# A change to a kernel

A Trainium2 kernel in Tile. Each change is traced through the code before it is run; then its result is given, and at the end why.

## The inputs

The reference program's inputs, by name, type and shape:

~~~text
x: float32 [4, 512, 256]
ctx_1024: float32 [4, 1601, 256]
L0_xattn_gamma_media: float32 [256]
L0_xattn_beta_media: float32 [256]
L0_xattn_gamma_lat: float32 [256]
L0_xattn_beta_lat: float32 [256]
L0_xattn_Wq: float32 [256, 1024]
L0_xattn_bq: float32 [1024]
L0_xattn_Wkv: float32 [256, 2048]
L0_xattn_bkv: float32 [2048]
L0_xattn_Wo: float32 [1024, 256]
L0_xattn_bo: float32 [256]
L0_ffn_w_router: float32 [256, 8]
L0_ffn_w1: float32 [8, 256, 1024]
L0_ffn_w2: float32 [8, 1024, 256]
L0_ffn_bias: float32 [1, 1, 256]
L1_xattn_Wq: float32 [256, 256]
L1_xattn_Wk: float32 [256, 256]
L1_xattn_Wv: float32 [256, 256]
L1_ffn_W1: float32 [8, 256, 1024]
L1_ffn_b1: float32 [8, 1024]
L1_ffn_W2: float32 [8, 1024, 256]
L1_ffn_b2: float32 [8, 256]
L1_ffn_Wr: float32 [256, 8]
L1_ffn_br: float32 [8]
~~~

## The kernel

This version passes the check below. Parts that the changes do not touch are left out, as marked.

~~~python
from contextlib import ExitStack, contextmanager
import concourse.bass as bass
import concourse.tile as tile
from concourse import mybir
from concourse._compat import with_exitstack
from concourse.masks import make_identity
F32 = mybir.dt.float32
I32 = mybir.dt.int32
AF = mybir.ActivationFunctionType
ALU = mybir.AluOpType
AX = mybir.AxisListType
PSUM = bass.MemoryType.PSUM
DRAM = bass.MemoryType.DRAM
P = 128
B, S, D = 4, 512, 256
M = 1601
NT = S // P
NX = B * NT
DC = D // P
# ... lines 20 to 24 left out
NM = -(-M // P)
TAIL = M - (NM - 1) * P
NB = -(-L // P)
# ... lines 28 to 30 left out
HG = P // DH1
E, FF = 8, 1024
FC = FF // P
CAP = 2 * B * S // E
SLOTS = E * CAP
HALF = CAP // 2
CT = HALF // P
NOWHERE = 65536.0
T = B * S
G = 256
GR = G // P
# ... lines 42 to 48 stand in the diff
WIDE = WB2 + FC
KV = DC * M + NM * D
assert KV >= 2 * WIDE - WB1
def rows_of(i, n, tail):
    return tail if i == n - 1 else P
@with_exitstack
def xattn_ffn_twice(ctx: ExitStack, tc: tile.TileContext, a: dict, out: bass.AP):
    nc = tc.nc
    @contextmanager
    def in_order(*engines):
        block = nc.cur_bb.bb
        start = len(block.instructions)
        yield
        assert nc.cur_bb.bb is block
        last = {}
        for k, ins in enumerate(block.instructions):
# ... lines 65 to 77 left out
    const = ctx.enter_context(tc.tile_pool(name="const", bufs=1))
    dram = ctx.enter_context(tc.tile_pool(name="dram", bufs=1, space=DRAM))
    ident = const.tile([P, P], F32, name="ident")
    make_identity(nc, ident)
# ... lines 82 to 88 left out
    def ln_moments(pool, src, n, tail=P, mv=None, some=None):
# ... lines 90 to 93 left out
        for i in some or range(n):
            r = rows_of(i, n, tail)
            st = pool.tile([P, 6], F32, tag="bnst", name="st")
            nc.vector.bn_stats(st[:r], src[:r, i, :])
            nc.vector.bn_aggr(mv[:r, i, :], st[:r])
# ... lines 99 to 107 left out
    def ln_scale(pool, mv, n, root=None):
# ... lines 109 to 111 left out
        nc.vector.tensor_tensor(t, rs, rs, ALU.mult)
        nc.vector.tensor_tensor(t, t, ve, ALU.mult)
        nc.vector.tensor_scalar(t, t, -0.5, 1.5, ALU.mult, ALU.add)
# ... lines 115 to 124 left out
    def transposed(psum, tag, dst, src, n):
        for c in range(DC):
            tp = psum.tile([P, 4, P], F32, tag=tag, name="tp")
# ... lines 128 to 136 left out
    rows_a = dram.tile([E * G, PAY], F32, name="rows_a")
# ... lines 138 to 157 left out
    before = const.tile([P, P], F32, name="before")
# ... lines 159 to 171 left out
    slot = [const.tile([P, NX], I32, name=f"slot{k}") for k in range(2)]
    wr = const.tile([P, DC, E], F32, name="wr")
    bias = const.tile([P, D], F32, name="bias")
    def route(b, rt, wide_rt, psum, tag):
# ... lines 176 to 187 left out
        def choose():
# ... lines 189 to 202 left out
            nc.vector.tensor_reduce(m, sc, AX.X, ALU.max)
            nc.vector.tensor_tensor(sc, sc, spread(m), ALU.subtract)
            nc.scalar.activation(sc, sc, AF.Exp)
            nc.vector.tensor_reduce(m, sc, AX.X, ALU.add)
            nc.vector.reciprocal(m, m)
            nc.vector.tensor_tensor(sc, sc, spread(m), ALU.mult)
            hot, chosen = [], []
            for k in range(2):
                pk, ck, hk, cand = prob[k][:, mine_b], small(f"c{k}"), wide(f"hot{k}"), wide("cand")
                nc.vector.tensor_reduce(pk, sc, AX.X, ALU.max)
                nc.vector.tensor_tensor(cand, sc, spread(pk), ALU.is_equal)
                nc.vector.scalar_tensor_tensor(cand, cand, -64.0, iota, ALU.mult, ALU.add)
                nc.vector.tensor_reduce(ck, cand, AX.X, ALU.min)
                nc.vector.tensor_tensor(hk, cand, spread(ck), ALU.is_equal)
                nc.vector.tensor_scalar(ck, ck, 64.0, None, ALU.add)
                if k == 0:
                    nc.vector.scalar_tensor_tensor(sc, hk, -4.0, sc, ALU.mult, ALU.add)
                hot.append(hk)
                chosen.append(ck)
# ... lines 222 to 236 left out
            for k in range(2):
                off, at, mine = small("off"), small("at"), wide("mine")
                nc.vector.tensor_tensor(mine, hot[k], ps, ALU.mult)
                nc.vector.tensor_reduce(off, mine, AX.X, ALU.add)
                nc.vector.scalar_tensor_tensor(at, chosen[k], float(CAP), off, ALU.mult, ALU.add)
                nc.vector.tensor_scalar(off, off, float(CAP), NOWHERE, ALU.is_ge, ALU.mult)
                nc.vector.tensor_tensor(at, at, off, ALU.add)
                nc.vector.tensor_copy(slot[k][:, mine_b], at)
        def send():
            for t in range(NT):
                for k in range(2):
                    j = b * NT + t
                    nc.gpsimd.indirect_dma_start(
                        out=slot_x[:, :],
                        out_offset=bass.IndirectOffsetOnAxis(ap=slot[k][:, j : j + 1], axis=0),
                        in_=xn[:, t, :],
                        in_offset=None,
                        bounds_check=SLOTS - 1,
                        oob_is_err=False,
                    )
        return [normalize, choose, send]
    def collect(b):
# ... lines 259 to 265 stand in the diff
                out_offset=None,
                in_=slot_y[:, :],
                in_offset=bass.IndirectOffsetOnAxis(ap=slot[k][:, j : j + 1], axis=0),
                bounds_check=SLOTS - 1,
                oob_is_err=False,
            )
            got.append(g)
        return got, [lambda t=t, k=k: one_of(t, k) for t in range(NT) for k in range(2)]
    def add_collected(b, got, tiles=range(NT)):
        for t in tiles:
            for k in range(2):
                j = b * NT + t
                xs = x[b][:, t, :]
                nc.vector.scalar_tensor_tensor(
                    xs, got[2 * t + k], prob[k][:, j : j + 1], xs, ALU.mult, ALU.add
                )
    lane_i = brief.tile([P, 1], I32, name="lane_i")
    nc.gpsimd.iota(lane_i, pattern=[[0, 1]], base=0, channel_multiplier=1)
    lane = const.tile([P, 1], F32, name="lane")
    nc.vector.tensor_copy(lane, lane_i)
    number_i = brief.tile([P, NG], I32, name="number_i")
    nc.gpsimd.iota(number_i, pattern=[[1, NG]], base=0, channel_multiplier=0)
    number = const.tile([P, NG], F32, name="number")
    nc.vector.tensor_copy(number, number_i)
    brief_of.close()
    full = const.tile([P, T // G], F32, name="full")
    nc.vector.tensor_scalar(full, number[:, : T // G], float(G), None, ALU.mult)
    notafter = const.tile([P, E, E], F32, name="notafter")
    for e in range(E):
        nc.vector.memset(notafter[:, e, :], 0.0)
        nc.vector.memset(notafter[:, e, : e + 1], 1.0)
# ... lines 297 to 299 left out
    place_a = [const.tile([P, NX], I32, name=f"place_a{k}") for k in range(2)]
    place_b = [const.tile([P, NX], I32, name=f"place_b{k}") for k in range(2)]
# ... lines 302 to 310 left out
    def clear_rows(empty):
        for rows in (rows_a, rows_b):
            n = rows.shape[0]
            for i in range(0, n, 4 * P):
                some = rows[i : min(i + 4 * P, n), :]
                tc.keep_in_program_order(
                    nc.sync.dma_start(
                        some.rearrange("(p r) d -> p r d", p=P),
                        empty.unsqueeze(1).to_broadcast([P, some.shape[0] // P, PAY]),
                    )
                )
                yield
    def route2(b, two, psum, tag, first=0, n=NT):
        xb = x[b][:, first : first + n, :]
        pay = two.tile([P, n, PAY], F32, tag="pay", name="pay")
        mv = ln_moments(two, xb, n)
        root = ln_root(two, mv, n)
        yield
# ... lines 329 to 345 left out
        ps = psum.tile([P, n, E], F32, tag=tag, name="ps_l2")
# ... lines 347 to 361 left out
        lg, wb, keep, rest = wide("lg"), wide("wb"), wide("keep"), wide("rest")
# ... lines 363 to 395 left out
        ps = psum.tile([P, n, E], F32, tag=tag, name="ps_c2")
# ... lines 397 to 405 left out
        for k in range(2):
            off, place, at, out_of = small("off2"), wide("place"), small("at2"), small("out_of")
# ... lines 408 to 427 left out
        tp = psum.tile([P, 4, P], F32, tag=tag, name="tp_w")
# ... lines 429 to 445 left out
        for rows, at in ((rows_a, place_a), (rows_b, place_b))[b == B - 1 :]:
            for k in range(2):
                for t in range(n):
                    j = b * NT + first + t
                    nc.gpsimd.indirect_dma_start(
# ... lines 451 to 453 left out
                        in_offset=None,
# ... lines 455 to 458 left out
    with ExitStack() as st:
        w = st.enter_context(tc.tile_pool(name="a_w", bufs=1, side="right"))
        gone = st.enter_context(tc.tile_pool(name="a_gone", bufs=1, side="right"))
        rt = st.enter_context(tc.tile_pool(name="a_rt", bufs=1, side="right"))
        one = st.enter_context(tc.tile_pool(name="a_one", bufs=1))
        two = st.enter_context(tc.tile_pool(name="a_two", bufs=2))
        ps_s = st.enter_context(tc.tile_pool(name="a_ps_s", bufs=1, space=PSUM))
        ps_t = st.enter_context(tc.tile_pool(name="a_ps_t", bufs=2, space=PSUM))
        ps_o = st.enter_context(tc.tile_pool(name="a_ps_o", bufs=1, space=PSUM))
# ... lines 468 to 479 left out
        def load_ctx(b):
            t = gone.tile([P, NM, D], F32, tag="ctx", name="ctx_b")
            full = (NM - 1) * P
# ... lines 483 to 518 left out
        def keys_input(b, ctx_b):
            state = {}
# ... lines 521 to 524 left out
            def latents():
                state["lat"] = lat = gone.tile([P, NT, D], F32, tag="lat", name="lat")
# ... lines 527 to 534 left out
            def group(src, n0, n, col, gb, tail, total):
                for c in range(DC):
                    tp = ps_t.tile([P, 4, P], F32, tag="t", name="tp")
                    width = 0
# ... lines 539 to 545 left out
                    at = col
                    while at < col + width:
# ... lines 548 to 550 left out
                        of = flat[:, at - col : at - col + m]
                        if m <= 32:
                            to = kvin[:, c, c0, k, :m]
                        else:
                            to = kvin[:, c, c0 : c0 + m // 32, k, :]
                            of = of.rearrange("p (c i) -> p c i", i=32)
                        if c:
                            nc.scalar.activation(
# ... lines 559 to 562 left out
                                bias=gb[:, 1, c : c + 1],
# ... lines 564 to 571 left out
            def first(n0):
# ... lines 573 to 576 left out
                for i in range(n):
                    r = rows_of(n0 + i, NM, TAIL)
                    st = two.tile([P, 6], F32, tag="bnst", name="st")
# ... lines 580 to 584 left out
                for i in range(n):
                    r = rows_of(n0 + i, NM, TAIL)
                    of = ctx_b[:r, n0 + i, :]
# ... lines 588 to 590 left out
            if b == 0:
                steps = [latents, latents_again, lambda: group(state["lat"], 0, NT, 0, gbl, P, NT)]
# ... lines 593 to 607 left out
        def queries_keys(h):
# ... lines 609 to 624 left out
            def keys(k):
# ... lines 626 to 635 left out
                to = kT.rearrange("p (k j) -> p k j", k=4)
# ... lines 637 to 749 left out
        tiles = {}
# ... lines 751 to 755 left out
        for n in range(n_steps + 4):
# ... lines 757 to 787 left out
            if 1 <= n <= n_steps:
                p = (n - 1) // 2
                if n % 2:
                    tiles[p] = two.tile([P, NB, 2 * P], F32, tag="pT", name="pT")
# ... lines 792 to 797 left out
                    tiles[n // 2, "of"] = (inv, h, b, t // 2)
# ... lines 799 to 803 left out
            if 0 <= p < n_steps // 2:
                if part == 0:
                    tiles["ps"] = ps_o.tile([P, 2 * P], F32, tag="o", name="ps_o")
# ... lines 807 to 810 left out
                            tiles["ps"],
                            tiles[p],
                            v_of[part],
                            tiles[p, "of"][1],
# ... lines 815 to 822 left out
            if pieces and part == 1:
                tiles["oT"] = oT = two.tile([P, 2 * P], F32, tag="oT", name="oT")
                nc.scalar.copy(oT, tiles["ps"])
# ... lines 826 to 828 left out
    gat = ctx.enter_context(tc.tile_pool(name="gat", bufs=2 * NT))
    kvst = ctx.enter_context(ExitStack())
    kv1 = kvst.enter_context(tc.tile_pool(name="kv1", bufs=2))
    w1p = kvst.enter_context(tc.tile_pool(name="w1p", bufs=1))
# ... lines 833 to 838 left out
    cw = w1p.tile([P, DC * (M + 3 * D)], F32, name="cw")
# ... lines 840 to 843 left out
    def keys_values(psum, tag, b, evacuate=evacuate):
# ... lines 845 to 875 left out
        steps = [lambda j0=j0: some_keys(0, j0) for j0 in range(0, M, 512)]
# ... lines 877 to 927 left out
    rest = M // 512 * 512
# ... lines 929 to 933 left out
    def maxima(u, g):
# ... lines 935 to 938 left out
        at = 0
        for t, j0, n in pieces[g]:
            q0 = f * QH + t * P
            for i in range(HG):
                rows = slice(i * DH1, (i + 1) * DH1)
# ... lines 944 to 952 left out
        for pair in range(2):
            of = pss[pair][:, :, :at].rearrange("p i (t n) -> p t i n", n=n)
# ... lines 955 to 971 left out
        ps = banks["m"].tile([P, 2, QH], F32, tag="m", name="ps_r")
# ... lines 973 to 981 left out
    with ExitStack() as st:
        two = st.enter_context(tc.tile_pool(name="b_two", bufs=2, side="right"))
        rt = st.enter_context(tc.tile_pool(name="b_rt", bufs=1, side="right"))
        ps_h = st.enter_context(tc.tile_pool(name="b_ps_h", bufs=2, space=PSUM))
        ps_y = st.enter_context(tc.tile_pool(name="b_ps_y", bufs=1, space=PSUM))
        ps_t = st.enter_context(tc.tile_pool(name="b_ps_t", bufs=1, space=PSUM))
        ps_s = st.enter_context(tc.tile_pool(name="b_ps_s", bufs=2, space=PSUM))
        banks.update(s=ps_s, m=ps_t)
# ... lines 990 to 992 left out
        def fetched(e, half):
# ... lines 994 to 1000 left out
        def turned(e, half, sx, w1, w2):
            sxT = two.tile([P, DC, HALF], F32, tag="xT", name="sxT")
            tp = ps_t.tile([P, DC, CT, P], F32, tag="m", name="tp_x")
            for c in range(DC):
                for t in range(CT):
                    nc.tensor.transpose(tp[:, c, t, :], sx[:, t, c * P : (c + 1) * P], ident)
            nc.vector.tensor_copy(sxT, tp.rearrange("p c t q -> p c (t q)"))
            return e, half, sxT, w1, w2
        def hidden(e, half, sxT, w1, w2):
            hT = two.tile([P, FC, HALF], F32, tag="hT", name="hT")
            for f0 in range(0, FC, 2):
                ps = ps_h.tile([P, 2, HALF], F32, tag="h", name="ps_h")
                for f in range(2):
                    for c in range(DC):
                        nc.tensor.matmul(
                            ps[:, f, :],
                            lhsT=w1[:, c, (f0 + f) * P : (f0 + f + 1) * P],
                            rhs=sxT[:, c, :],
                            start=c == 0,
                            stop=c == DC - 1,
                        )
                nc.scalar.activation(hT[:, f0 : f0 + 2, :], ps, AF.Gelu_apprx_tanh)
            return e, half, hT, w2
# ... lines 1024 to 1037 left out
        def all_experts(half, beside):
            here = turned(*fetched(0, half))
            last = None
            for e in range(E):
# ... lines 1042 to 1045 left out
                if e + 1 < E:
                    here = turned(*fetched(e + 1, half))
# ... lines 1048 to 1052 left out
            assert next(beside, None) is None
        empty = rt.tile([P, PAY], F32, name="empty")
        nc.gpsimd.memset(empty, 0.0)
        nc.gpsimd.memset(empty[:, D : D + 1], NOWHERE)
        def clears():
            for e in range(E):
# ... lines 1059 to 1063 left out
                yield
            yield from clear_rows(empty)
        clear = clears()
        kvs = []
        def keys_first():
            normalize()
            yield
            choose()
            send()
            yield
            *kv, steps = keys_values(ps_s, "s", 0)
            kvs.append(kv)
            for k, f in enumerate(steps):
                f()
                if k % 2:
                    yield
        normalize, choose, send = route(B - 1, rt, soon, ps_t, "m")
        all_experts(0, keys_first())
        ps = ps_t.tile([P, 2, E], F32, tag="m", name="ps_r")
# ... lines 1083 to 1085 left out
        nc.vector.tensor_scalar(odd[:, 0, :], ps[:, 0, :], float(HALF), None, ALU.is_gt)
        nc.vector.tensor_scalar(odd[:, 1, :], ps[:, 1, :], float(HALF), None, ALU.is_lt)
        odds = rt.tile([P, 1], F32, name="odds")
        nc.vector.tensor_reduce(odds, odd.rearrange("p k e -> p (k e)"), AX.X, ALU.add)
        odds_i = rt.tile([P, 1], I32, name="odds_i")
        nc.vector.tensor_copy(odds_i, odds)
        again = nc.values_load(odds_i[0:1, 0:1], min_val=0, max_val=2 * E)
        with tc.If(again > 0):
            for half in range(2):
                for e in range(E):
                    results(*hidden(*turned(*fetched(e, half))))
        got0, steps = collect(0)
        for f in steps:
            f()
        def keys_next():
            *kv, steps = keys_values(ps_s, "s", 1)
            kvs.append(kv)
            for f in steps[:6]:
                f()
            yield
            add_collected(0, got0)
            for k, f in enumerate(steps[6:]):
                f()
                if k % 3 == 2:
                    yield
            begin(0)
            for _ in queries(0, qTs[0]):
                yield
            load_queries(0)
            for g in range(len(pieces)):
                maxima(0, g)
                yield
            negated(0)
# ... lines 1119 to 1124 stand in the diff
        six = st.enter_context(tc.tile_pool(name="c_six", bufs=6))
        ps_s = st.enter_context(tc.tile_pool(name="c_ps_s", bufs=3, space=PSUM))
        ps_o = st.enter_context(tc.tile_pool(name="c_ps_o", bufs=1, space=PSUM))
        ps_m = st.enter_context(tc.tile_pool(name="c_ps_m", bufs=1, space=PSUM))
        banks.update(s=ps_s, m=ps_m)
        keyed = [one.tile([P, 2, M], F32, name=f"keyed{o}") for o in range(DC)]
        of_ones = ones[:, 0:1].to_broadcast([P, M])
        for t in keyed:
            nc.scalar.activation(t[:, 0], of_ones, AF.Copy, scale=in_row[:, 0:1])
            nc.vector.tensor_scalar(t[:, 1], of_ones, in_row[:, 0:1], None, ALU.mult)
# ... lines 1135 to 1143 left out
        sums = {}
        def weights(u, j):
            b, o, f = units[u]
            r = rows_of(j, NM, TAIL)
            ps = ps_s.tile([P, 2, 512], F32, tag="s", name="ps_w")
# ... lines 1149 to 1158 left out
            if j in (0, by_pool[0]):
                pT = two.tile([P, 2, 512], F32, tag=f"sum{k}", name=f"sum{k}")
                sums[u, k] = pT
# ... lines 1162 to 1165 left out
        def add_weights(u, j, pT):
# ... lines 1167 to 1169 left out
            r = rows_of(j, NM, TAIL)
            to = sums[u, k][:r]
            (nc.gpsimd if k else nc.vector).tensor_tensor(to, to, pT[:r], ALU.add)
        def weigh(u, j, pT, ps):
            b, o, f = units[u]
            r = rows_of(j, NM, TAIL)
            for i in range(HG):
                h = o * HG + i
                pair, s = divmod(i, 2)
                nc.tensor.matmul(
# ... lines 1180 to 1183 left out
                    stop=j == NM - 1,
                )
        def closing(u, ps):
# ... lines 1187 to 1189 left out
            yield
            ps = ps_m.tile([P, QH], F32, tag="m", name="ps_n")
            for k in range(2):
                for i in range(HG):
                    pair, s = divmod(i, 2)
                    nc.tensor.matmul(
                        ps[i * DH1 : (i + 1) * DH1, :],
                        lhsT=ones[:, :DH1],
                        rhs=sums[u, k][:, s, pair * QH : (pair + 1) * QH],
# ... lines 1199 to 1201 left out
            by = one.tile([P, QH], F32, tag="by", name="by")
            nc.scalar.copy(by, ps)
            yield
            ps = ps_m.tile([P, 2 * P + 2 * HG], F32, tag="m", name="tp_o")
            tp, tot = ps[:, : 2 * P], ps[:, 2 * P :]
            for t in range(2):
                nc.tensor.transpose(tp[:, t * P : (t + 1) * P], oT[:, t * P : (t + 1) * P], ident)
                nc.tensor.matmul(
                    tot[:, t * HG : (t + 1) * HG],
                    lhsT=by[:, t * P : (t + 1) * P],
                    rhs=ident[:, ::DH1],
# ... lines 1213 to 1217 left out
            got = one.tile([P, 2 * HG, DH1], F32, tag="got", name="got")
            nc.vector.tensor_tensor(
                got,
                tp.rearrange("p (h d) -> p h d", d=DH1),
                inv.unsqueeze(2).to_broadcast([P, 2 * HG, DH1]),
                ALU.mult,
            )
            xs = x[b][:, 2 * f : 2 * f + 2, o * P : (o + 1) * P]
            nc.vector.tensor_tensor(
                xs, xs, got.rearrange("p (t h) d -> p t (h d)", t=2), ALU.add
            )
        n_units, per_batch = len(units), 4 * NM
        at = {}
        first_weights = []
# ... lines 1232 to 1250 stand in the diff
            for k in range(count):
                put(step + k * every, lambda: next(gen, None))
        for u in range(1, n_units):
            put(NM * u - 5, lambda u=u: negated(u))
            put(NM * u - 4, lambda u=u: to_row(u))
            put(NM * u - 12, lambda u=u: load_queries(u))
        for b in range(B):
            s0 = per_batch * b
            if b:
                put(s0 - 10, lambda b=b: load_keys(b, 0))
                put(s0, lambda b=b: load_keys(b, 1))
                spread(s0 + 10, route2(b - 1, one, ps_s, "s"), 2, 24)
            if b + 1 < B:
                put(s0 + 1, lambda b=b: begin(b + 1))
                got, steps = collect(b + 1)
                for k, f in enumerate(steps):
                    put(s0 + 1 + k, f)
                for t in range(NT):
                    put(
                        s0 + 14 + 2 * t,
                        lambda b=b, got=got, t=t: add_collected(b + 1, got, (t,)),
                    )
                def later(b=b):
                    yield from queries(b + 1, qTs[b + 1])
                spread(s0 + 22, later(), 2, 5)
            if 1 <= b and b + 1 < B:
                def projected(b=b):
                    *kv, steps = keys_values(ps_s, "s", b + 1, nc.scalar.copy)
                    kvs.append(kv)
                    yield
                    for f in steps:
                        f()
# ... lines 1283 to 1288 stand in the diff
        for g in range(3):
            maxima(1, g)
        ahead = {}
        for u in range(1, n_units):
            for g in range(len(pieces)):
                step = NM * u - 6 - NM + 2 * g
                if step >= 0 or g >= 3:
                    ahead.setdefault(max(step, 0) // 2, []).append((u, g))
        held = []
        for step in range(0, NM * n_units + 10, 2):
            fresh = []
            for k in range(step, step + 2):
                u, j = divmod(k, NM)
                if u < n_units:
                    fresh.append((u, j, weights(u, j)))
                if k == step:
                    for g in ahead.pop(step // 2, ()):
                        maxima(*g)
            for h in held:
                add_weights(*h)
            for uw, jw, pT in held:
# ... lines 1310 to 1312 left out
                if jw == NM - 1:
                    ending = closing(uw, ps_of)
                    next(ending)
                    put(step + 4, lambda ending=ending: next(ending))
                    put(step + 6, lambda ending=ending: next(ending, None))
            for k in range(step, step + 2):
                for f in at.pop(k, []):
                    f()
            held = fresh
        assert not at and not ahead, (sorted(at), sorted(ahead))
    soonst.close()
    with ExitStack() as st:
        one = st.enter_context(tc.tile_pool(name="d_one", bufs=1))
# ... lines 1326 to 1354 stand in the diff
            if e < len(first_weights):
                w = first_weights[e]
            else:
                t = room(e)
                tc.keep_in_program_order(
                    nc.sync.dma_start(t, a["wall"][e * P : (e + 1) * P, :])
                )
                w = columns(t)
            def share_of(to, weights):
# ... lines 1364 to 1397 stand in the diff
            for f in range(FC):
                nc.tensor.matmul(
                    ps,
                    lhsT=hT[:, f, r * P : (r + 1) * P],
                    rhs=w(WB1 + f * D, D),
                    start=f == 0,
                    stop=f == FC - 1,
                )
            return ps
        flat_out = out.rearrange("b s d -> (b s) d")
        def add_out(y, to, n=T):
            nc.gpsimd.indirect_dma_start(
                out=flat_out[:n, :],
                out_offset=bass.IndirectOffsetOnAxis(ap=to, axis=0),
                in_=y,
                in_offset=None,
                bounds_check=n - 1,
                oob_is_err=False,
# ... lines 1416 to 1424 stand in the diff
            return t.unsqueeze(at).to_broadcast(shape)
        def table():
            ps = ps_t.tile([P, 2, E], F32, tag="t", name="ps_n")
            for k, t in enumerate((taken2, taken_a)):
                nc.tensor.matmul(ps[:, k, :], lhsT=ones, rhs=t, start=True, stop=True)
            ps_x = ps_t.tile([P, NX], F32, tag="t", name="ps_x")
# ... lines 1431 to 1500 stand in the diff
                )
                rows.append(got)
            t = room(k)
            nc.gpsimd.indirect_dma_start(
# ... lines 1505 to 1517 stand in the diff
            yield from route2(B - 1, two, ps_t, "t")
            yield from table()
# ... lines 1520 to 1562 stand in the diff
                    nc.vector.memset(acc, 0.0)
                    for r in range(GR):
                        j = b * NT + t0 + r
                        got = spare.tile([P, PAY], F32, tag=f"rows{r}", name=f"again{r}")
                        nc.vector.memset(got, 0.0)
                        for of, at in ((rows_a, place_a), (rows_b, place_b)):
                            nc.gpsimd.indirect_dma_start(
                                out=got,
                                out_offset=None,
                                in_=of[:, :],
                                in_offset=bass.IndirectOffsetOnAxis(
                                    ap=at[0][:, j : j + 1], axis=0
                                ),
                                bounds_check=of.shape[0] - 1,
                                oob_is_err=False,
                            )
                        rows.append(got)
                    xT = turned(rows, spare)
                    for e in range(E):
                        t = room(2 + e % 2)
                        nc.sync.dma_start(t, a["wall"][e * P : (e + 1) * P, :])
                        w = columns(t)
                        hT = hidden(w, xT, spare)
                        for r in range(GR):
                            ps = second(w, hT, r)
                            nc.vector.scalar_tensor_tensor(
                                acc[:, r, :],
                                ps,
                                extra[:, b * NT + t0 + r, e : e + 1],
                                acc[:, r, :],
                                ALU.mult,
                                ALU.add,
                            )
                    for r in range(GR):
# ... lines 1597 to 1602 stand in the diff
        return np.ascontiguousarray(np.asarray(v).reshape(-1, P).T)
    g = {k: np.asarray(v) for k, v in inputs.items()}
    bkv = g["L0_xattn_bkv"]
    a = {
        "x": g["x"],
        "ctx": g["ctx_1024"],
        "ctxT": g["ctx_1024"].transpose(0, 2, 1),
        "gamma_media": by_partition(g["L0_xattn_gamma_media"]),
        "beta_media": by_partition(g["L0_xattn_beta_media"]),
        "gamma_lat": by_partition(g["L0_xattn_gamma_lat"]),
# ... lines 1613 to 1623 left out
        "bias": g["L0_ffn_bias"].reshape(D),
        "wqT": g["L1_xattn_Wq"].T,
        "wkT": g["L1_xattn_Wk"].T,
        "wvT": g["L1_xattn_Wv"].T,
        "wall": np.concatenate(
            [
                g["L1_ffn_W1"].reshape(E, DC, P, FF).transpose(0, 2, 1, 3).reshape(E * P, WB1),
                g["L1_ffn_W2"].reshape(E, FC, P, D).transpose(0, 2, 1, 3).reshape(E * P, FC * D),
                g["L1_ffn_b1"].reshape(E, FC, P).transpose(0, 2, 1).reshape(E * P, FC),
            ],
            axis=1,
# ... lines 1635 to 1640 left out
def kernel(**inputs):
# ... lines 1642 to 1645 left out
    for name, v in _laid_out(inputs).items():
        full = f"in_{name}_dram"
        arrays[full] = v
        aps[name] = nc.dram_tensor(
            full, v.shape, mybir.dt.from_np(v.dtype), kind="ExternalInput"
# ... lines 1651 to 1656 left out
~~~

## The check

Each version is built for the chip and then run in the instruction-level simulator with its race detector on. The run must end, and the outputs must be finite and agree with the reference within bounds. A version can fail by a data race, a semaphore race, a deadlock, NaN or inf, wrong values, a read of memory that it has not written, or a refusal by the build. The simulator fills memory that was never written with NaN and refuses most reads of bytes that still belong to an earlier tile. Tile gives a tile its slot at its first write; tiles of one tag take their slots in the order in which the code first writes them, while other ready work may be reordered; a deadlock over slots is found when the kernel is built.

## Change 1, to the kernel above

~~~diff
--- before.py
+++ after.py
@@ -42,7 +42,9 @@
 PLACES = T + G
 ROWS = E * PLACES
 NG = (2 * T - 2 * G + E * (G - 1)) // G
-SURE = 13
+SURE = [True, True, False] * 3 + [True, True, True, False]
+SURE_LONG = sum(SURE)
+SURE_SHORT = len(SURE) - SURE_LONG
 PAY = D + 1 + E
 WB1 = DC * FF
 WB2 = WB1 + FC * D
@@ -259,7 +261,7 @@
         got = []
         def one_of(t, k):
             j = b * NT + t
-            g = gat.tile([P, D], F32, tag="g", name="g")
+            g = gat.tile([P, PAY], F32, tag="g", name="g")[:, :D]
             nc.vector.memset(g, 0.0)
             nc.gpsimd.indirect_dma_start(
                 out=g,
@@ -1119,6 +1121,27 @@
             to_row(0)
         all_experts(1, keys_next())
         assert next(clear, None) is None
+    def turned_rows(rows, xT, tp):
+        for c in range(DC):
+            for r, some in enumerate(rows):
+                nc.tensor.transpose(tp[:, c, r, :], some[:, c * P : (c + 1) * P], ident)
+        nc.vector.tensor_copy(xT, tp.rearrange("p c r q -> p c (r q)"))
+    def hidden_some(w, xT, hT, f0, ps):
+        n = xT.shape[-1]
+        for f in range(2):
+            for c in range(DC):
+                at = c * FF + (f0 + f) * P
+                nc.tensor.matmul(
+                    ps[:, f, :n],
+                    lhsT=w(at, P),
+                    rhs=xT[:, c, :],
+                    start=c == 0,
+                    stop=c == DC - 1,
+                )
+        for f in range(2):
+            nc.scalar.activation(
+                hT[:, f0 + f, :], ps[:, f, :n], AF.Gelu, bias=w(WB2 + f0 + f, 1)
+            )
     with ExitStack() as st:
         one = st.enter_context(tc.tile_pool(name="c_one", bufs=1))
         two = st.enter_context(tc.tile_pool(name="c_two", bufs=2))
@@ -1232,19 +1255,32 @@
         def load_first_weights():
             gs = []
             for i in range(0, WB1, D):
-                g = gat.tile([P, D], F32, tag="g", name="w_g")
+                g = gat.tile([P, PAY], F32, tag="g", name="w_g")[:, :D]
                 nc.sync.dma_start(g, a["wall"][:P, i : i + D])
                 gs.append(g)
             t = kv1.tile([P, KV], F32, tag="kv", name="w_kv")
             rest = t[:, WIDE:]
             nc.sync.dma_start(rest[:, : WIDE - WB1], a["wall"][:P, WB1:])
             nc.sync.dma_start(t[:, :WIDE], a["wall"][P : 2 * P, :])
-            nc.sync.dma_start(cw[:, :WIDE], a["wall"][2 * P : 3 * P, :])
             def first(i, n):
                 return gs[i // D][:, i % D : i % D + n] if i < WB1 else rest[:, i - WB1 : i - WB1 + n]
             first_weights.append(first)
             first_weights.append(lambda i, n: t[:, i : i + n])
-            first_weights.append(lambda i, n: cw[:, i : i + n])
+        first_rows = []
+        first_h = cw[:, : FC * G].rearrange("p (f q) -> p f q", f=FC)
+        first_x = cw[:, FC * G : (FC + DC) * G].rearrange("p (c q) -> p c q", c=DC)
+        def load_first_rows():
+            for r in range(2 * GR):
+                got = gat.tile([P, PAY], F32, tag="g", name="r_g")
+                nc.sync.dma_start(got, rows_a[r * P : (r + 1) * P, :])
+                first_rows.append(got)
+        def turn_first():
+            ps = ps_s.tile([P, DC, GR, 2 * P], F32, tag="s", name="tp_f")
+            turned_rows(first_rows[:GR], first_x, ps.rearrange("p c r q -> p (c r q)")[:, : 2 * G].rearrange("p (c r q) -> p c r q", c=DC, r=GR))
+        def first_layer(fs):
+            for f0 in fs:
+                ps = ps_s.tile([P, 2, 512], F32, tag="s", name="ps_f")
+                hidden_some(first_weights[0], first_x, first_h, f0, ps)
         def put(step, *fs):
             at.setdefault(step, []).extend(fs)
         def spread(step, gen, every=1, count=8):
@@ -1283,6 +1319,10 @@
                         yield
                 spread(s0 + 2, projected(), 2, 16)
         put(per_batch * (B - 1) + 4, load_first_weights)
+        put(NM * n_units - 6, load_first_rows)
+        put(NM * n_units - 2, turn_first)
+        put(NM * n_units + 2, lambda: first_layer(range(0, FC // 2, 2)))
+        put(NM * n_units + 5, lambda: first_layer(range(FC // 2, FC, 2)))
         load_keys(0, 0)
         load_keys(0, 1)
         ordered = st.enter_context(in_order(*computing))
@@ -1326,29 +1366,29 @@
         two = st.enter_context(tc.tile_pool(name="d_two", bufs=2))
         three = st.enter_context(tc.tile_pool(name="d_three", bufs=3))
         new = st.enter_context(tc.tile_pool(name="d_new", bufs=1))
-        five = st.enter_context(tc.tile_pool(name="d_five", bufs=5))
+        eight = st.enter_context(tc.tile_pool(name="d_eight", bufs=8))
         ps_h = st.enter_context(tc.tile_pool(name="d_ps_h", bufs=3, space=PSUM))
         ps_y = st.enter_context(tc.tile_pool(name="d_ps_y", bufs=2, space=PSUM))
         ps_t = st.enter_context(tc.tile_pool(name="d_ps_t", bufs=2, space=PSUM))
         spare = st.enter_context(tc.tile_pool(name="d_spare", bufs=1))
         def told(rows, share_of):
-            to = five.tile([P, GR], I32, tag="to", name="to")
-            share = five.tile([P, GR], F32, tag="share", name="share")
-            for r in range(GR):
-                nc.vector.tensor_copy(to[:, r : r + 1], rows[r][:, D : D + 1])
-                share_of(share[:, r : r + 1], rows[r][:, D + 1 :])
-            return rows, to, share
+            to = eight.tile([P, GR], I32, tag="to", name="to")
+            share = eight.tile([P, GR], F32, tag="share", name="share")
+            for r, some in enumerate(rows):
+                nc.vector.tensor_copy(to[:, r : r + 1], some[:, D : D + 1])
+                share_of(share[:, r : r + 1], some[:, D + 1 :])
+            return to, share
         def room(k):
+            if k % 4 == 0:
+                return cw[:, :WIDE]
             if k % 4 == 2:
-                return cw[:, :WIDE]
-            if k % 4 == 3:
                 return new.tile([P, WIDE], F32, tag="w", name="w_e")
             return kv1.tile([P, KV], F32, tag="kv", name="w_e")[:, :WIDE]
         def columns(t):
             return lambda i, n: t[:, i : i + n]
         def first_tile(e):
-            rows = []
-            for r in range(GR):
+            rows = first_rows[e * GR : (e + 1) * GR]
+            for r in range(len(rows), GR):
                 got = three.tile([P, PAY], F32, tag=f"rows{r}", name=f"rows{r}")
                 nc.sync.dma_start(got, rows_a[e * G + r * P : e * G + (r + 1) * P, :])
                 rows.append(got)
@@ -1364,34 +1404,16 @@
                 nc.vector.tensor_copy(to, weights[:, e : e + 1])
             return w, rows, share_of
         def turned(rows, two=two):
-            xT = two.tile([P, DC, G], F32, tag="xT2", name="xT2")
-            tp = ps_t.tile([P, DC, GR, P], F32, tag="t", name="tp2")
-            for c in range(DC):
-                for r in range(GR):
-                    nc.tensor.transpose(tp[:, c, r, :], rows[r][:, c * P : (c + 1) * P], ident)
-            nc.vector.tensor_copy(xT, tp.rearrange("p c r q -> p c (r q)"))
+            n = len(rows)
+            xT = two.tile([P, DC, G], F32, tag="xT2", name="xT2")[:, :, : n * P]
+            tp = ps_t.tile([P, DC, n, P], F32, tag="t", name="tp2")
+            turned_rows(rows, xT, tp)
             return xT
         def hidden(w, xT, two=two):
-            hT = two.tile([P, FC, G], F32, tag="hT2", name="hT2")
+            n = xT.shape[-1]
+            hT = two.tile([P, FC, G], F32, tag="hT2", name="hT2")[:, :, :n]
             for f0 in range(0, FC, 2):
-                ps = ps_h.tile([P, 2, G], F32, tag="h", name="ps_h2")
-                for f in range(2):
-                    for c in range(DC):
-                        at = c * FF + (f0 + f) * P
-                        nc.tensor.matmul(
-                            ps[:, f, :],
-                            lhsT=w(at, P),
-                            rhs=xT[:, c, :],
-                            start=c == 0,
-                            stop=c == DC - 1,
-                        )
-                for f in range(2):
-                    nc.scalar.activation(
-                        hT[:, f0 + f, :],
-                        ps[:, f, :],
-                        AF.Gelu,
-                        bias=w(WB2 + f0 + f, 1),
-                    )
+                hidden_some(w, xT, hT, f0, ps_h.tile([P, 2, G], F32, tag="h", name="ps_h2"))
             return hT
         def second(w, hT, r):
             ps = ps_y.tile([P, D], F32, tag="y", name="ps_y2")
@@ -1416,9 +1438,9 @@
                 compute_op=ALU.add,
             )
         def results(w, to, share, hT, n=T):
-            for r in range(GR):
+            for r in range(hT.shape[-1] // P):
                 ps = second(w, hT, r)
-                y = five.tile([P, D], F32, tag=f"y{r}", name=f"y{r}")
+                y = eight.tile([P, D], F32, tag=f"y{r}", name=f"y{r}")
                 nc.vector.tensor_scalar(y, ps, share[:, r : r + 1], None, ALU.mult)
                 add_out(y, to[:, r : r + 1], n)
         def bc(t, shape, at):
@@ -1431,70 +1453,97 @@
             nc.tensor.matmul(ps_x, lhsT=ones, rhs=over, start=True, stop=True)
             count = one.tile([P, 2, E], F32, name="count")
             nc.vector.tensor_copy(count, ps)
-            counts = one.tile([P, 2], F32, name="counts")
-            nc.vector.tensor_reduce(counts[:, 1:], ps_x, AX.X, ALU.add)
+            counts = one.tile([P, 4], F32, name="counts")
+            nc.vector.tensor_reduce(counts[:, 3:], ps_x, AX.X, ALU.add)
             yield
             skip = one.tile([P, E], F32, name="skip")
             nc.vector.tensor_scalar(skip, count[:, 1, :], float(G), None, ALU.min)
             rest = one.tile([P, E], F32, name="rest")
             nc.vector.tensor_tensor(rest, count[:, 0, :], skip, ALU.subtract)
             steps = one.tile([P, E, T // G], F32, name="steps")
+            beyond_p = one.tile([P, E], F32, name="beyond_p")
+            nc.vector.tensor_scalar(beyond_p, rest, -float(P), None, ALU.add)
             nc.vector.tensor_tensor(
-                steps, bc(rest, [P, E, T // G], 2), bc(full, [P, E, T // G], 1), ALU.is_gt
+                steps, bc(beyond_p, [P, E, T // G], 2), bc(full, [P, E, T // G], 1), ALU.is_gt
             )
             tiles = one.tile([P, E], F32, name="tiles")
             nc.vector.tensor_reduce(tiles, steps, AX.X, ALU.add)
-            upto = one.tile([P, E], F32, name="upto")
-            sums = one.tile([P, E, E], F32, name="sums")
-            nc.vector.tensor_tensor(sums, bc(tiles, [P, E, E], 1), notafter, ALU.mult)
-            nc.vector.tensor_reduce(upto, sums, AX.X, ALU.add)
-            nc.vector.tensor_copy(counts[:, :1], upto[:, E - 1 :])
+            behind = one.tile([P, E], F32, name="behind")
+            nc.vector.scalar_tensor_tensor(behind, tiles, float(G), skip, ALU.mult, ALU.add)
+            short = one.tile([P, E], F32, name="short")
+            nc.vector.tensor_tensor(short, count[:, 0, :], behind, ALU.is_gt)
             yield
-            past = one.tile([P, NG, E], F32, name="past")
-            nc.vector.tensor_tensor(
-                past, bc(number, [P, NG, E], 2), bc(upto, [P, NG, E], 1), ALU.is_ge
-            )
-            which = one.tile([P, NG], F32, name="which")
-            nc.vector.tensor_reduce(which, past, AX.X, ALU.add)
-            w_at = one.tile([P, NG], F32, name="w_at")
-            w_idx = one.tile([P, NG], I32, name="w_idx")
-            nc.vector.tensor_scalar(w_at, which, float(E - 1), float(P), ALU.min, ALU.mult)
-            nc.vector.tensor_scalar(w_at, w_at, lane[:, 0:1], None, ALU.add)
-            nc.vector.tensor_copy(w_idx, w_at)
-            mine = one.tile([P, NG, E], F32, name="mine2")
-            nc.vector.tensor_scalar(mine, past, -1.0, 1.0, ALU.mult, ALU.add)
-            nc.vector.tensor_tensor(mine[:, :, 1:], mine[:, :, 1:], past[:, :, : E - 1], ALU.mult)
-            yield
-            spent = one.tile([P, NG, E], F32, name="spent")
-            x_at = one.tile([P, NG], F32, name="x_at")
-            nc.vector.tensor_tensor(spent, past, bc(tiles, [P, NG, E], 1), ALU.mult)
-            nc.vector.tensor_reduce(x_at, spent, AX.X, ALU.add)
-            nc.vector.tensor_tensor(x_at, number, x_at, ALU.subtract)
-            held = one.tile([P, NG], F32, name="held")
-            nc.vector.tensor_scalar(held, which, float(E), float(G), ALU.is_lt, ALU.mult)
-            nc.vector.tensor_tensor(x_at, x_at, held, ALU.mult)
-            nc.vector.tensor_tensor(spent, mine, bc(skip, [P, NG, E], 1), ALU.mult)
-            nc.vector.tensor_reduce(held, spent, AX.X, ALU.add)
-            nc.vector.tensor_tensor(x_at, x_at, held, ALU.add)
-            nc.vector.scalar_tensor_tensor(x_at, which, float(PLACES), x_at, ALU.mult, ALU.add)
-            nc.vector.tensor_scalar(x_at, x_at, lane[:, 0:1], None, ALU.add)
-            x_idx = one.tile([P, GR, NG], I32, name="x_idx")
-            nc.vector.tensor_copy(x_idx[:, 0, :], x_at)
-            for r in range(1, GR):
-                nc.vector.tensor_scalar(x_at, x_at, float(P), None, ALU.add)
-                nc.vector.tensor_copy(x_idx[:, r, :], x_at)
-            state.update(mine=mine, w_idx=w_idx, x_idx=x_idx, counts=counts)
+            for k, (of, n, width, places) in enumerate(
+                ((tiles, NG, GR, skip), (short, E, 1, behind))
+            ):
+                def two_dim(name, n=n, k=k):
+                    return one.tile([P, n], F32, name=f"{name}{k}")
+                upto = two_dim("upto", E)
+                sums = one.tile([P, E, E], F32, name=f"sums{k}")
+                nc.vector.tensor_tensor(sums, bc(of, [P, E, E], 1), notafter, ALU.mult)
+                nc.vector.tensor_reduce(upto, sums, AX.X, ALU.add)
+                nc.vector.tensor_copy(counts[:, k + 1 : k + 2], upto[:, E - 1 :])
+                past = one.tile([P, n, E], F32, name=f"past{k}")
+                nc.vector.tensor_tensor(
+                    past, bc(number[:, :n], [P, n, E], 2), bc(upto, [P, n, E], 1), ALU.is_ge
+                )
+                which = two_dim("which")
+                nc.vector.tensor_reduce(which, past, AX.X, ALU.add)
+                yield
+                w_at = two_dim("w_at")
+                w_idx = one.tile([P, n], I32, name=f"w_idx{k}")
+                nc.vector.tensor_scalar(w_at, which, float(E - 1), float(P), ALU.min, ALU.mult)
+                nc.vector.tensor_scalar(w_at, w_at, lane[:, 0:1], None, ALU.add)
+                nc.vector.tensor_copy(w_idx, w_at)
+                mine = one.tile([P, n, E], F32, name=f"mine2{k}")
+                nc.vector.tensor_scalar(mine, past, -1.0, 1.0, ALU.mult, ALU.add)
+                nc.vector.tensor_tensor(
+                    mine[:, :, 1:], mine[:, :, 1:], past[:, :, : E - 1], ALU.mult
+                )
+                yield
+                spent = one.tile([P, n, E], F32, name=f"spent{k}")
+                x_at, held = two_dim("x_at"), two_dim("held")
+                nc.vector.tensor_tensor(spent, mine, bc(places, [P, n, E], 1), ALU.mult)
+                nc.vector.tensor_reduce(x_at, spent, AX.X, ALU.add)
+                if k == 0:
+                    ahead = two_dim("ahead")
+                    nc.vector.tensor_tensor(spent, past, bc(of, [P, n, E], 1), ALU.mult)
+                    nc.vector.tensor_reduce(ahead, spent, AX.X, ALU.add)
+                    nc.vector.tensor_tensor(ahead, number, ahead, ALU.subtract)
+                    nc.vector.tensor_scalar(held, which, float(E), float(G), ALU.is_lt, ALU.mult)
+                    nc.vector.tensor_tensor(ahead, ahead, held, ALU.mult)
+                    nc.vector.tensor_tensor(x_at, x_at, ahead, ALU.add)
+                nc.vector.scalar_tensor_tensor(
+                    x_at, which, float(PLACES), x_at, ALU.mult, ALU.add
+                )
+                nc.vector.tensor_scalar(x_at, x_at, lane[:, 0:1], None, ALU.add)
+                x_idx = one.tile([P, width, n], I32, name=f"x_idx{k}")
+                nc.vector.tensor_copy(x_idx[:, 0, :], x_at)
+                for r in range(1, width):
+                    nc.vector.tensor_scalar(x_at, x_at, float(P), None, ALU.add)
+                    nc.vector.tensor_copy(x_idx[:, r, :], x_at)
+                state[k == 0] = (mine, w_idx, x_idx)
+                yield
+            more = one.tile([P, 2], F32, name="more")
+            for k, sure in enumerate((SURE_LONG, SURE_SHORT)):
+                nc.vector.tensor_scalar(
+                    more[:, k : k + 1], counts[:, k + 1 : k + 2], float(sure), None, ALU.is_gt
+                )
+            nc.vector.tensor_tensor(counts[:, :1], more[:, :1], more[:, 1:], ALU.add)
+            nc.vector.tensor_tensor(counts[:, :1], counts[:, :1], counts[:, 3:], ALU.add)
+            state["counts"] = counts
         state = {}
-        def further_tile(i, k, three=three):
+        def further_tile(i, k, long):
+            mine, w_idx, x_idx = state[long]
             rows = []
-            for r in range(GR):
+            for r in range(GR if long else 1):
                 got = three.tile([P, PAY], F32, tag=f"rows{r}", name=f"rows{r}")
                 nc.gpsimd.indirect_dma_start(
                     out=got,
                     out_offset=None,
                     in_=rows_b[:, :],
                     in_offset=bass.IndirectOffsetOnAxis(
-                        ap=state["x_idx"][:, r, i : i + 1], axis=0
+                        ap=x_idx[:, r, i : i + 1], axis=0
                     ),
                     bounds_check=ROWS + G - 1,
                     oob_is_err=False,
@@ -1505,13 +1554,13 @@
                 out=t,
                 out_offset=None,
                 in_=a["wall"],
-                in_offset=bass.IndirectOffsetOnAxis(ap=state["w_idx"][:, i : i + 1], axis=0),
+                in_offset=bass.IndirectOffsetOnAxis(ap=w_idx[:, i : i + 1], axis=0),
                 bounds_check=E * P - 1,
                 oob_is_err=False,
             )
             def share_of(to, weights):
                 of = two.tile([P, E], F32, tag="told", name="told")
-                nc.vector.tensor_tensor(of, weights, state["mine"][:, i, :], ALU.mult)
+                nc.vector.tensor_tensor(of, weights, mine[:, i, :], ALU.mult)
                 nc.vector.tensor_reduce(to, of, AX.X, ALU.add)
             return columns(t), rows, share_of
         def routing():
@@ -1520,43 +1569,44 @@
         rest = routing()
         fetched = [first_tile(0), first_tile(1)]
         more = [lambda e=e: first_tile(e) for e in range(2, E)]
-        more += [lambda i=i: further_tile(i, E + i) for i in range(SURE)]
-        more.append(lambda: further_tile(SURE, E + SURE, spare))
+        for k, long in enumerate(SURE):
+            i = sum(long == other for other in SURE[:k])
+            more.append(lambda i=i, k=k, long=long: further_tile(i, E + k, long))
         def ready(w, rows, share_of):
-            return (w, turned(rows), *told(rows, share_of)[1:])
+            return (w, turned(rows), *told(rows, share_of))
+        n = E + len(SURE)
         last = None
+        w, rows, share_of = fetched.pop(0)
+        here = (w, None, *told(rows, share_of))
         next(rest)
-        here = ready(*fetched.pop(0))
-        for i in range(E + SURE):
+        for i in range(n):
             w, xT, to, share = here
-            hT = hidden(w, xT)
-            for _ in range(2):
+            hT = hidden(w, xT) if i else first_h
+            for _ in range(3):
                 next(rest, None)
             if more:
                 fetched.append(more.pop(0)())
-            if i + 1 < E + SURE:
+            if i + 1 < n:
                 here = ready(*fetched.pop(0))
             next(rest, None)
             if last:
                 results(*last)
             next(rest, None)
             last = (w, to, share, hT, T - S if i < E else T)
-            if i == E + SURE - 3:
-                counts_i = one.tile([P, 2], I32, name="counts_i")
+            if i == n - 3:
+                counts_i = one.tile([P, 4], I32, name="counts_i")
                 tc.keep_in_program_order(nc.vector.tensor_copy(counts_i, state["counts"]))
         results(*last)
         assert next(rest, None) is None
-        n_tiles = nc.values_load(counts_i[0:1, 0:1], min_val=0, max_val=NG)
-        ties = nc.values_load(counts_i[0:1, 1:2], min_val=0, max_val=E * T)
-        def beyond(i, fetched=None):
+        def count_of(k, most):
+            return nc.values_load(counts_i[0:1, k : k + 1], min_val=0, max_val=most)
+        def beyond(n_tiles, i, most, long):
             with tc.If(n_tiles > i):
-                w, xT, to, share = ready(*(fetched or further_tile(i, 2 + i % 2)))
+                w, xT, to, share = ready(*further_tile(i, 2 + i % 2, long))
                 results(w, to, share, hidden(w, xT))
-                if i + 1 < NG:
-                    beyond(i + 1)
-        assert (E + SURE) % 4 < 2
-        beyond(SURE, fetched.pop())
-        with tc.If(ties > 0):
+                if i + 1 < most:
+                    beyond(n_tiles, i + 1, most, long)
+        def ties():
             for b in range(B):
                 for t0 in range(0, NT, GR):
                     rows, acc = [], spare.tile([P, GR, D], F32, tag="acc", name="acc")
@@ -1597,6 +1647,11 @@
                         to = spare.tile([P, 1], I32, tag="to", name="to_t")
                         nc.vector.tensor_copy(to, rows[r][:, D : D + 1])
                         add_out(acc[:, r, :], to)
+        with tc.If(count_of(0, 2 + E * T) > 0):
+            beyond(count_of(1, NG), SURE_LONG, NG, True)
+            beyond(count_of(2, E), SURE_SHORT, E, False)
+            with tc.If(count_of(3, E * T) > 0):
+                ties()
 def _laid_out(inputs):
     import numpy as np
     def by_partition(v):
~~~

### Trace

1. The hunks in order.
 - Constants: `SURE` becomes a list of 13 booleans. True count is 2·3+3 = 9, so `SURE_LONG` = 9 and `SURE_SHORT` = 4.
 - `collect`: tag `g` of pool `gat` widens from D=256 to PAY=D+1+E=265 floats, sliced to `[:, :D]`.
 - New helpers `turned_rows` and `hidden_some` use TensorE, VectorE and ScalarE.
 - `load_first_weights`: the `g` tiles widen and the third expert no longer goes into `cw`. New `load_first_rows` (tag `g`), `turn_first`, `first_layer` (PSUM tag `s`), with `first_h` and `first_x` inside `cw`.
 - Four new `put` calls.
 - Phase d: pool `five` becomes `eight`, `room` is renumbered, and `first_tile` takes from `first_rows`.
 - `turned`, `hidden` and `results` take their width from their operands.
 - `table` builds a long and a short list; `further_tile`, the main loop and the conditional tail follow it.

2. Geometry. P=128, S=512, so NT=4. D=256, so DC=2. FF=1024, FC=8. G=256, GR=2. WB1 = 2·1024 = 2048, WB2 = 4096, WIDE = 4104. M=1601, so NM=13 and `per_batch` = 52. The batches tile the units evenly by the `per_batch * b` arithmetic, so 4 batches give 16 units and 208 weight steps. The loop `range(0, NM * n_units + 10, 2)` covers k = 0 to 217. The new steps are 202, 206, 210 and 213, all inside it, so `assert not at` has nothing left from them.

3. `cw` capacity. `first_h` takes columns 0 to 2047 (FC·G = 2048), and `first_x` takes 2048 to 2559. `cw` has 2·(1601+768) = 4738 columns. Both views fit and do not overlap. The last `keys_values` call in phase c is for batch 3, spread from step 106 at most to 136; the new writes start at 206. That place is clean.

4. PSUM of the new phase-c tiles. `turn_first` asks for `[P, DC, GR, 2 * P]`, 1024 floats, the same 4096 bytes as `[P, 2, 512]`, so tag `s` does not grow. Its flattened `[:, : 2 * G]` is 512 columns, exactly bank one, rearranged to (2,2,128). In `first_layer`, `ps[:, f, :n]` with n=256 begins at column 0 or 512, one bank for each f. Each f group finishes its two matmuls before the next begins, so no open group has its written bits cleared.

5. Now the slots of tag `g`. Does the pool have room for what is live? The pool is printed as `gat = ctx.enter_context(tc.tile_pool(name="gat", bufs=2 * NT))`, which is 8 slots, and no hunk changes that line. `load_first_weights`, at step 3·52+4 = 160, runs `for i in range(0, WB1, D)`: i = 0, 256, ..., 1792, which is 8 tiles. First trip: `gs[0]`; middle: `gs[4]`; last: `gs[7]`. The earlier `g` tiles are from `collect(3)`, written at steps 105 to 112 and read by `add_collected` at 118 to 124, so the 8 slots do come free. After step 160 all 8 slots hold expert 0's first-layer weights.

6. `load_first_rows`, at step 202, then does `got = gat.tile([P, PAY], F32, tag="g", name="r_g")` for r in `range(2 * GR)`, four more tiles of the same tag. Those need four of the slots that `gs` holds. A slot can be given only after every access to its old tile has finished. Who reads `gs`, and when?

7. The readers come through `first(i, n)`, which returns `gs[i // D]` for i < 2048. In `hidden_some`, `at = c * FF + (f0 + f) * P`. For f0=0, f=0, c=0, at=0, giving `gs[0]`; for c=1, at=1024, giving `gs[4]`. In a middle trip, f0=4, f=0, c=0 gives at=512, `gs[2]`. Last: f0=6, f=1, c=1 gives at=1920, `gs[7]`. These calls are made by `first_layer` at steps 210 and 213 only. Phase d computes no first layer for expert 0: `hT = hidden(w, xT) if i else first_h`. The old version read `gs` in phase d and needed no ninth `g` tile before that, at least in the printed lines.

8. So does any read of `gs` come before step 202? No printed line does one. The matmuls that finish with `gs[0]` have `rhs=xT[:, c, :]`, which is `first_x`. `first_x` is written by `turned_rows(first_rows[:GR], first_x, ...)` at step 206, whose transposes read `first_rows[0]` and `first_rows[1]`. Those are written by `nc.sync.dma_start(got, rows_a[r * P : (r + 1) * P, :])` at step 202.

9. The circle is now closed on the page:
 - The DMA into `first_rows[0]` needs a slot of tag `g`, and so the release of a `gs` tile.
 - The release of every `gs` tile needs a `first_layer` matmul.
 - Each such matmul needs `first_x`.
 - `first_x` needs the transposes of `first_rows[0]` and `[1]`.

 Could reordering help? All 8 `gs` tiles are read only by `first_layer`, so whichever slot is taken, the release is downstream of the rows. Could the rows take slots before the weights? The tiles of one tag are first written in code order, and 160 precedes 202. Neither route breaks the circle.

10. Remaining places. Space: `gat` rows grow by 36 bytes before padding, and `eight` adds three buffers of two 1 KiB `y` tags; the total cannot be formed from the printed lines.

11. `rows_a` freshness at 202: `route2(2, ...)` is spread over steps 166 to 212, and its `yield`s are mostly left out, so whether its scatters into `rows_a` are traced before 202 is not shown. Nothing rests on it here.

12. Phase d reuse of `cw`. `room(4)` gives `cw[:, :WIDE]`, covering `first_h`. Expert 4 is fetched at i=2, and expert 0's `results` reads `first_h` at i=1, so the overwrite follows in program order and is tracked. `room(3)` and `room(5)` take `kv1` tiles; the fetch of 5 is at i=3, after expert 1's `results` at i=2. These close.

13. The table. `further_tile` first runs at i=6. By then the loop has advanced `rest` five times per trip for six trips, plus one initial step, but route2's yields are hidden, so the fill of `state[True]` cannot be counted exactly. If it were late, Python would raise a KeyError while building. In value terms, `beyond_p` makes a long tile only where the remainder after whole tiles exceeds 128, and `short` takes a remainder of 1 to 128 through `behind`, which is consistent. `n - 3` = 18, late in the loop for `counts_i`.

14. Weighing. The slot circle is certain on every schedule: 12 tiles, 8 slots, and the freeing reads depend on the waiting writes. Stale rows or a late table entry remain only possible and rest on unseen lines. The forecast is that the build finds a deadlock over the slots of tag `g` between `load_first_rows` and `first_layer`.

Verdict before the run: it deadlocks (chance of passing: 4 in 100).

### Result

The version deadlocked.

~~~text
DeadlockException: Deadlock detected!
Tile r_g_15959 (needed by I-15960, InstDMACopy from kernel.py::1275) is waiting for a slot of tag 'g' of pool 'gat' (bufs=8); all of that tag's slots are held by w_g_15003, w_g_15005, w_g_15007, w_g_15009, w_g_15011, w_g_15013, w_g_15015, w_g_15017.
If the tiles on a line above must be live at the same time, raise bufs= for their tag or give some of them another tag.
  line 1708, in kernel: with tile.TileContext(nc) as tc:
~~~

## Trying a fix

Step 9 found this: r_g_15959 is load_first_rows's first tile, and the eight w_g tiles, w_g_15003 to w_g_15017, fill tag 'g' (bufs=8). Moving those weights to the 2178 columns of cw behind first_x breaks the circle without more space.

~~~diff
--- before.py
+++ after.py
@@ -1254,9 +1254,7 @@
         first_weights = []
         def load_first_weights():
-            gs = []
-            for i in range(0, WB1, D):
-                g = gat.tile([P, PAY], F32, tag="g", name="w_g")[:, :D]
-                nc.sync.dma_start(g, a["wall"][:P, i : i + D])
-                gs.append(g)
+            after = (FC + DC) * G
+            head = cw[:, after : after + WB1]
+            nc.sync.dma_start(head, a["wall"][:P, :WB1])
             t = kv1.tile([P, KV], F32, tag="kv", name="w_kv")
             rest = t[:, WIDE:]
@@ -1264,5 +1262,5 @@
             nc.sync.dma_start(t[:, :WIDE], a["wall"][P : 2 * P, :])
             def first(i, n):
-                return gs[i // D][:, i % D : i % D + n] if i < WB1 else rest[:, i - WB1 : i - WB1 + n]
+                return head[:, i : i + n] if i < WB1 else rest[:, i - WB1 : i - WB1 + n]
             first_weights.append(first)
             first_weights.append(lambda i, n: t[:, i : i + n])
~~~

The weights take columns 2560 to 4607 of cw's 4738, beside first_h and first_x, so r_g tiles wait only for collected tiles read by step 124. The old kernel already wrote cw's first 4104 columns at step 160; the next 504 are likely dead then too. Expert 4's load follows the reads. Remaining risks are hidden: whether batch 2's scatters into rows_a precede step 202, the table's timing, and phase d's space. A pass is more likely than not. Chance of passing: 72 in 100.

The patched version passed the check.

The run confirms that the patch cures the fault and that the space fits with the wider `g`; the patched version was not run on a chip. It gives up the independence of expert 0's first-layer weights from `cw`: their load now waits for the last use of those columns. That the added 504 columns were dead by step 160 was a guess at left-out lines, and the matching outputs agree with it.

## Why change 1 failed

The deciding rule is the one stated with the check: a tile takes its slot at its first write, and tiles of one tag are first written in code order. The rows therefore cannot take their slots ahead of the weights.

What protected these lines before the change was that no printed line asks for a `g` tile after the weights, so nothing had to wait for their slots; expert 0's first layer read them in phase d.

On a chip. The build stops while the instructions are being ordered, so no program exists and nothing reaches a chip.

The trace in hindsight. The cause was reached: steps 5 to 9 decide it.

Step 13 is false twice. "five times per trip for six trips, plus one initial step" gives 31, but `for _ in range(3)` also runs in trip 6 before `further_tile`, so 34 advances precede it. "only where the remainder after whole tiles exceeds 128" is false as well: `rest` = 256 has remainder 0 and still makes one long tile, since 128 > 0.

Step 11 rested on left-out lines. The patched version keeps that read of `rows_a` at step 202 and the same table, and passed. It also keeps the wider `g` and the pool `eight`, so the space doubt of step 10 is settled: they fit.

To carry over. When a change adds tiles to a tag whose `bufs` are already all held, list the accesses that must finish before the holders are released, and check that none of them waits, directly or through other work, for the new tiles to be written.
